# A change to a kernel

A Trainium2 kernel in raw Bass. Each change is traced through the code before it is run; then its result is given, and at the end why.

## The reference

~~~python
import numpy as np
import jax
import jax.numpy as jnp
def _softmax(x, axis=-1):
    return jax.nn.softmax(x, axis=axis)
def _gelu(x):
    return jax.nn.gelu(x, approximate=True)
def _silu(x):
    return jax.nn.silu(x)
def _sigmoid(x):
    return jax.nn.sigmoid(x)
def _layernorm(x, axis=-1, eps=1e-05):
    m = jnp.mean(x, axis=axis, keepdims=True)
    v = jnp.var(x, axis=axis, keepdims=True)
    return (x - m) / jnp.sqrt(v + eps)
def _scatter_add(tgt, idx, src, axis=0):
    return tgt.at[idx].add(src)
def _segment_sum(src, seg, n):
    return jax.ops.segment_sum(src, seg, n)
kernel_name = 'mk_rec_standalone_d1_rec_r8_8dce69'
def setup_inputs(seed: int=0):
    np.random.seed(seed)
    _w = jnp.asarray
    def _rec_inputs():
        import jax
        import jax.numpy as jnp
        _rk = jax.random.key(seed)
        r_inputs = -0.000520686 + 1.00062 * jax.random.normal(jax.random.fold_in(_rk, 1), (512, 32, 32), jnp.float32)
        return r_inputs
    r_inputs = _rec_inputs()
    def _L0_rec_setup():
        import jax, jax.numpy as jnp
        import numpy as np
        B, N, K = (256, 32, 32)
        CIN_SIZE = [128, 128]
        key = jax.random.key(seed)
        k1, k2, k3 = jax.random.split(key, 3)
        inputs = jax.random.normal(k1, (B, N, K), dtype=jnp.float32)
        W0 = jax.random.normal(k2, (N * N, CIN_SIZE[0]), dtype=jnp.float32) * 0.04
        W1 = jax.random.normal(k3, (N * CIN_SIZE[0], CIN_SIZE[1]), dtype=jnp.float32) * 0.02
        return {'inputs': inputs, 'W0': W0, 'W1': W1}
    _L0_rec_all = _L0_rec_setup()
    _L0_rec_in = {k: v for k, v in _L0_rec_all.items() if k in ('W0', 'W1')}
    del _L0_rec_all
    return {'r_inputs': r_inputs, 'L0_rec_W0': _L0_rec_in['W0'], 'L0_rec_W1': _L0_rec_in['W1']}
def reference(r_inputs, L0_rec_W0, L0_rec_W1):
    import jax
    import jax.numpy as jnp
    def _L0_rec_ref(inputs, W0, W1):
        import jax, jax.numpy as jnp
        import numpy as np
        B, N, K = (256, 32, 32)
        CIN_SIZE = [128, 128]
        b, n, k = inputs.shape
        x = inputs
        res = []
        for W in (W0, W1):
            prev = x.shape[1]
            z = jnp.einsum('bhd,bmd->bhmd', inputs, x).reshape(b, n * prev, k)
            x = jnp.einsum('bpd,pj->bjd', z, W)
            res.append(x)
        out = jnp.sum(jnp.concatenate(res, axis=1), axis=-1)
        return out
    y = _L0_rec_ref(r_inputs, L0_rec_W0, L0_rec_W1)
    return y
_drawn_inputs = setup_inputs
def setup_inputs(seed=0):
    import zlib
    import numpy as np
    out = dict(_drawn_inputs(seed))
    spreads = {}
    factors = {}
    for name, (base, spread) in spreads.items():
        noise = np.random.default_rng([zlib.crc32(name.encode()), seed]).standard_normal(out[name].shape)
        drawn = base * np.exp(spread * noise) if base else spread * noise
        out[name] = jnp.asarray(drawn.astype(out[name].dtype))
    for name, factor in factors.items():
        out[name] = (out[name] * factor).astype(out[name].dtype)
    return out
~~~

## The kernel

This version passes the check below. Parts that the changes do not touch are left out, as marked.

~~~python
from contextlib import ExitStack
import concourse.bass as bass
from concourse import mybir
F32 = mybir.dt.float32
ALU = mybir.AluOpType
ACT = mybir.ActivationFunctionType
P = 128
BATCH, FIELDS, DIMS, J = 512, 32, 32, 128
HALF, EIGHT, FOUR = FIELDS // 2, FIELDS // 4, FIELDS // 8
HALVES, BLOCKS, QUARTETS = 2, FIELDS // EIGHT, FIELDS // FOUR
GROUP_B = P // DIMS
QUAD = 4
OCT = 2 * QUAD
OCTS = BATCH // (OCT * GROUP_B)
UNIT = 2
UNITS = OCTS // UNIT
UNIT_GROUPS = UNIT * OCT
CHUNKS = 2
CHUNK_OCTS = OCTS // CHUNKS
CHUNK_B = BATCH // CHUNKS
SIDE_B = CHUNK_B // 2
QUAD_B = QUAD * GROUP_B
EXTRA = FIELDS // 2
X_COLS = FIELDS + EXTRA
SLOT_GROUPS = 8
SLOTS_EACH = FIELDS // SLOT_GROUPS
GRAM_SLOTS = 8
PIECES = QUARTETS
EXTRA_ROUNDS = 2
NEAR, EXTRA_AT = 0, PIECES
FAR = EXTRA_AT + EXTRA_ROUNDS
ACROSS = FAR + PIECES
STAGED = ACROSS + PIECES
ACROSS_ORDER = (0, 1, 4, 5, 2, 3, 6, 7)
NATURAL1, NATURAL2 = PIECES, PIECES // 2
WARM = 6
HJ = FIELDS * J
def early_kernel(nc, x_dims, w0_turned, w0_rows, w1, out):
    with ExitStack() as ctx:
        def sb(name, shape, dt=F32):
            return ctx.enter_context(nc.sbuf_tensor(name, shape, dt))
        def sem(name):
            return ctx.enter_context(nc.semaphore(name))
        x = [sb(f"x{r}", [P, UNIT_GROUPS, FIELDS]) for r in range(2)]
        xe = [sb(f"xe{r}", [P, UNIT_GROUPS, X_COLS]) for r in range(2)]
        xb = [sb(f"xb{r}", [P, GROUP_B, UNIT_GROUPS, FIELDS]) for r in range(2)]
        z1 = [sb(f"z1_{r}", [P, OCT, P]) for r in range(2)]
        z2 = [sb(f"z2_{r}", [P, OCT, P]) for r in range(2)]
        t1 = sb("t1", [P, FIELDS, CHUNK_B])
        t2 = sb("t2", [P, HALF, CHUNK_B])
        te = sb("te", [P, FIELDS, SIDE_B])
        gram = sb("gram", [P, 2, GRAM_SLOTS, SIDE_B])
        v1 = sb("v1", [P, FIELDS, J])
        v2 = sb("v2", [P, HALF, J])
        ve = sb("ve", [P, SLOTS_EACH, J])
        flip1 = sb("flip1", [P, FIELDS, J])
        flip2 = sb("flip2", [P, HALF, J])
        moved_e = sb("moved_e", [P, SLOTS_EACH, J])
        near_stage = t1[:, 0:2 * PIECES, :].rearrange("p (s h) n -> p s (h n)", s=PIECES)
        extra_stage = v2[:, 0:HALF // 2, :].rearrange("p (s h) n -> p s (h n)", s=EXTRA_ROUNDS)
        far_stage = te[:, :, :].rearrange("p (s h) n -> p s (h n)", s=PIECES)
        across_stage = flip2[:, :, :].rearrange("p (s h) n -> p s (h n)", s=PIECES // 2)
        across_flip_stage = gram[:, :, :, :].rearrange("p c k b -> p (c k) b")\
            .rearrange("p (s h) n -> p s (h n)", s=PIECES // 2)
        w1_sb = sb("w1_sb", [P, FIELDS, J])
        w0_sb = sb("w0_sb", [P, FIELDS, FIELDS])
        te_slots = w0_sb[:, :, :].rearrange("p v h -> p (v h)").rearrange("p (c k b) -> p c k b", c=2, k=SLOTS_EACH)
        w_rows_sb = sb("w_rows_sb", [P, GRAM_SLOTS, J])
        w_cross = sb("w_cross", [P, FIELDS, FIELDS])
        w_cross_flip = sb("w_cross_flip", [P, BLOCKS, FIELDS, FOUR])
        w_half = sb("w_half", [P, HALVES, EIGHT, HALF])
        w_half_flip = sb("w_half_flip", [P, HALVES, HALF, EIGHT])
        w_pairs1 = sb("w_pairs1", [P, P])
        w_pairs2 = sb("w_pairs2", [P, P])
        w_extra = sb("w_extra", [P, 2, 2, QUARTETS])
        out_sb = sb("out_sb", [P, 2, CHUNK_B])
        t1_ps = [ctx.enter_context(nc.psum_tensor(f"t1_ps{k}", [P, 512], F32)) for k in range(3)]
        t2_ps = [ctx.enter_context(nc.psum_tensor(f"t2_ps{k}", [P, 512], F32)) for k in range(2)]
        te_ps = ctx.enter_context(nc.psum_tensor("te_ps", [P, 512], F32))
        acc_ps = [ctx.enter_context(nc.psum_tensor(f"acc_ps{c}", [P, 512], F32)) for c in range(CHUNKS)]
        staged_ps = [te_ps] + t1_ps + t2_ps + [acc_ps[1]]
        natural_ps = t1_ps + t2_ps + [acc_ps[1], te_ps]
        d_row1 = nc.dram_tensor("d_row1", (P, FIELDS, J), F32, kind="Internal").ap()
        d_flip1 = nc.dram_tensor("d_flip1", (FIELDS, P, J), F32, kind="Internal").ap()
        d_row2 = nc.dram_tensor("d_row2", (P, HALF, J), F32, kind="Internal").ap()
        d_flip2 = nc.dram_tensor("d_flip2", (HALF, P, J), F32, kind="Internal").ap()
        d_square = nc.dram_tensor("d_square", (2, QUARTETS, FIELDS, J), F32, kind="Internal").ap()
        d_extra = nc.dram_tensor("d_extra", (EXTRA, FIELDS, J), F32, kind="Internal").ap()
        d_te = nc.dram_tensor("d_te", (2, X_COLS, FIELDS, SIDE_B), F32, kind="Internal").ap()
        w0_loaded = sem("w0_loaded")
        w1_loaded = [sem(f"w1_loaded{k}") for k in range(PIECES)]
        w_rows_loaded = sem("w_rows_loaded")
        x_loaded = [sem(f"x_loaded{r}") for r in range(2)]
        zeros_made = sem("zeros_made")
        w_cross_cleared = sem("w_cross_cleared")
        xb_cleared = sem("xb_cleared")
        w_cross_made = sem("w_cross_made")
        w_extra_made = sem("w_extra_made")
        w_cross_flip_made = sem("w_cross_flip_made")
        w_half_made = sem("w_half_made")
        w_pairs_made = sem("w_pairs_made")
        staged_done = sem("staged_done")
        staged_copied = sem("staged_copied")
        flips_cleared = sem("flips_cleared")
# ... lines 105 to 115 left out
        ve_added = sem("ve_added")
# ... lines 117 to 120 left out
        te_done = sem("te_done")
# ... lines 122 to 127 left out
        t_used = sem("t_used")
        acc_done = sem("acc_done")
        acc_copied = sem("acc_copied")
        out_stored = sem("out_stored")
        ze_made = sem("ze_made")
        xe_copied = sem("xe_copied")
        X_LOADS = 1 + GROUP_B
        Z1_OPS = 3
        CROSS_OPS = (1, 3, 5, 6)
        NEAR_STORES, EXTRA_STORES = 8, 4
        block = ctx.enter_context(nc.Block())
        @block.sync
        def _(sp):
            def load_x(u):
                r = u % 2
                if u >= 2:
                    sp.wait_ge(te_done, UNIT * (u - 1))
                    sp.wait_ge(xe_copied, u - 1)
                else:
                    sp.wait_ge(xb_cleared, u + 1)
                cols = slice(u * UNIT_GROUPS * FIELDS, (u + 1) * UNIT_GROUPS * FIELDS)
                sp.dma_start(x[r][:, :, :].rearrange("p g f -> p (g f)"), x_dims[:, cols]).then_inc(x_loaded[r], 16)
                for b in range(GROUP_B):
                    rows = slice(b * DIMS, (b + 1) * DIMS)
                    sp.dma_start(xb[r][rows, b, :, :].rearrange("p g f -> p (g f)"), x_dims[rows, cols])\
                        .then_inc(x_loaded[r], 16)
            def load_w1(k):
                rows = slice(k * FOUR, (k + 1) * FOUR)
                sp.dma_start(w1_sb[:, rows, :], w1[:, rows, :]).then_inc(w1_loaded[k], 16)
            near_rows = d_row1[0:64, :, :].rearrange("(n r) h j -> n (r h) j", n=QUARTETS)
            near_flips = d_flip1[:, 0:64, :].rearrange("h (n r) j -> h n (r j)", n=QUARTETS)
            def near_cells(v, w, width=1):
                return near_stage[v * FIELDS:P, :, w * J:(w + width) * J]
            def clear_flips():
                sp.wait_ge(xb_cleared, 1)
                zeros = xb[0][0:FIELDS, 1:3, :, :].rearrange("p b g f -> p (b g f)").rearrange("p (n j) -> p n j", j=J)
                for r in (3, 6):
                    sp.dma_start(near_flips[:, :, r * J:(r + 1) * J], zeros).then_inc(flips_cleared, 16)
            def store_near_rows():
                sp.wait_ge(staged_copied, EXTRA_AT)
                for w, v, r in ((0, 1, 0), (1, 1, 3), (2, 2, 6)):
                    count = (FOUR - v) * FIELDS
                    target = near_rows[:, r * FIELDS:r * FIELDS + count, :].rearrange("n p j -> p n j")
                    sp.dma_start(target, near_cells(v, w)).then_inc(near_stored, 16)
            def store_near_flips():
                for v, w, r in ((0, 1, 0), (1, 2, 4), (2, 3, 7)):
                    count = FOUR - w
                    sp.dma_start(near_flips[:, :, r * J:(r + count) * J],
                                 near_cells(v, w, count)[0:FIELDS, :, :]).then_inc(near_stored, 16)
            def store_squares():
                for c, v in enumerate((0, 3)):
                    sp.dma_start(d_square[c].rearrange("n h j -> h n j"), near_cells(v, v)[0:FIELDS, :, :])\
                        .then_inc(near_stored, 16)
            def store_far(k):
                q, upper = divmod(k, 2)
                rows = slice(64 + q * 16, 80 + q * 16)
                sp.wait_ge(staged_copied, FAR + k + 1)
                if upper:
                    target = d_flip1[:, rows, :].rearrange("h (v w) j -> h v (w j)", v=FOUR)
                    sp.dma_start(target, far_stage[:, k, :]).then_inc(far_stored, 16)
                else:
                    target = d_row1[rows, :, :].rearrange("(w v) h j -> (v h) w j", w=FOUR)
                    sp.dma_start(target, far_stage[:, k, :].rearrange("p (w j) -> p w j", j=J)).then_inc(far_stored, 16)
            def store_across(half):
                sp.wait_ge(staged_copied, ACROSS + 2 * half + 2)
                target = d_row2[half * 64:(half + 1) * 64, :, :].rearrange("(w v) h j -> (v h) w j", v=EIGHT)
                cells = across_stage[:, 2 * half:2 * half + 2, :].rearrange("p s (w j) -> p (s w) j", j=J)
                sp.dma_start(target, cells).then_inc(across_stored, 16)
            def store_across_flips(half):
                sp.wait_ge(staged_copied, ACROSS + PIECES // 2 + 2 * half + 2)
                target = d_flip2[:, half * 64:(half + 1) * 64, :].rearrange("h (v w) j -> h v (w j)", v=EIGHT)
                cells = across_flip_stage[:, 2 * half:2 * half + 2, :].rearrange("p s n -> p (s n)")
                sp.dma_start(target, cells).then_inc(across_flip_stored, 16)
            def store_extra():
                sp.wait_ge(staged_copied, EXTRA_AT + EXTRA_ROUNDS)
                for c in range(4):
                    target = d_extra.rearrange("e (r c k) j -> e r c (k j)", r=EXTRA_ROUNDS, c=4)[:, :, c, :]
                    sp.dma_start(target, extra_stage[c * 32:c * 32 + EXTRA, :, :]).then_inc(extra_stored, 16)
            def load_extra():
                sp.wait_ge(extra_stored, 16 * EXTRA_STORES)
                sp.wait_ge(near_stored, 16 * NEAR_STORES)
                sp.dma_start(ve[:, :, :].rearrange("p h j -> p (h j)"),
                             d_extra.rearrange("e (s k) j -> (e s) (k j)", s=SLOT_GROUPS)).then_inc(ve_loaded, 16)
                sp.dma_start(moved_e[:, :, :].rearrange("p h j -> p (h j)"),
                             d_square.rearrange("c n (s k) j -> (c n s) (k j)", s=SLOT_GROUPS)).then_inc(ve_loaded, 16)
            def load_rows1():
                sp.wait_ge(near_stored, 16 * NEAR_STORES)
                sp.wait_ge(far_stored, 16 * PIECES)
                sp.dma_start(v1[:, :, :].rearrange("p h j -> p (h j)"), d_row1.rearrange("r h j -> r (h j)"))\
                    .then_inc(moved1_loaded, 16)
            def load_flips1():
                sp.wait_ge(near_stored, 16 * NEAR_STORES)
                sp.wait_ge(far_stored, 16 * PIECES)
                sp.wait_ge(flips_cleared, 16 * 2)
                sp.dma_start(flip1[:, :, :], d_flip1.rearrange("h r j -> r h j")).then_inc(moved1_loaded, 16)
            def load_rows2():
                sp.wait_ge(across_stored, 16 * HALVES)
                sp.wait_ge(extra_stored, 16 * EXTRA_STORES)
                sp.dma_start(v2[:, :, :].rearrange("p h j -> p (h j)"), d_row2.rearrange("r h j -> r (h j)"))\
                    .then_inc(moved2_loaded, 16)
            def load_flips2():
                sp.wait_ge(across_flip_stored, 16 * HALVES)
                sp.wait_ge(across_stored, 16 * HALVES)
                sp.dma_start(flip2[:, :, :], d_flip2.rearrange("h r j -> r h j")).then_inc(moved2_loaded, 16)
            def store_te(c):
                sp.wait_ge(te_copied, CHUNK_OCTS * (c + 1))
                for side in range(2):
                    rows = slice(side * 64, side * 64 + X_COLS)
                    sp.dma_start(d_te[side].rearrange("e h b -> e (h b)"),
                                 te[rows, :, :].rearrange("p h b -> p (h b)")).then_inc(te_stored, 16)
                sp.wait_ge(te_stored, 32 * (c + 1))
                if c > 0:
                    sp.wait_ge(acc_done, c)
                R = FIELDS * SIDE_B
                S = X_COLS * R
                slots = bass.AP(d_te.tensor, d_te.offset + FIELDS * R,
                                [[SLOTS_EACH * SIDE_B, P], [S, 2], [1, SLOTS_EACH * SIDE_B]])
                sp.dma_start(te_slots.rearrange("p c k b -> p c (k b)"), slots)\
                    .then_inc(te_slots_loaded, 16)
                grams = bass.AP(d_te.tensor, d_te.offset,
                                [[GRAM_SLOTS * SIDE_B, P], [S, 2], [1, GRAM_SLOTS * SIDE_B]])
                sp.dma_start(gram[:, :, :, :].rearrange("p c k b -> p c (k b)"), grams).then_inc(gram_loaded, 16)
            def store_out(c):
                sp.wait_ge(acc_copied, c + 1)
                cols = slice(c * CHUNK_B, (c + 1) * CHUNK_B)
                sp.dma_start(out[J:2 * J, cols], out_sb[:, 0, :]).then_inc(out_stored, 16)
                sp.dma_start(out[0:J, cols], out_sb[:, 1, :]).then_inc(out_stored, 16)
            sp.dma_start(w0_sb[:, :, :].rearrange("p v h -> p (v h)"), w0_turned).then_inc(w0_loaded, 16)
            for k in range(PIECES):
                load_w1(k)
# ... lines 258 to 265 left out
            load_rows1()
            for half in range(HALVES):
                store_across(half)
            for half in range(HALVES):
                store_across_flips(half)
            store_extra()
            load_extra()
            load_x(2)
            load_flips1()
            load_x(3)
            load_rows2()
            load_flips2()
            sp.dma_start(w_rows_sb[:, :, :].rearrange("p k j -> p (k j)"), w0_rows).then_inc(w_rows_loaded, 16)
            load_x(4)
            store_te(0)
            for u in range(5, UNITS):
                load_x(u)
            store_out(0)
            store_te(1)
            store_out(1)
            sp.wait_ge(out_stored, 32 * CHUNKS)
        @block.gpsimd
        def _(pool):
            pool.memset(out_sb[:, :, :], 0.0).then_inc(zeros_made, 1)
            for q in range(BLOCKS):
                own = slice(q * EIGHT, (q + 1) * EIGHT)
                pool.memset(w_cross[:, own, own], 0.0).then_inc(w_cross_cleared, 1)
            for r in range(2):
                pool.memset(xb[r][:, :, :, :], 0.0).then_inc(xb_cleared, 1)
            for u in range(UNITS):
                pool.wait_ge(x_loaded[u % 2], 16 * X_LOADS * (u // 2 + 1))
                if u >= 2:
                    pool.wait_ge(te_done, UNIT * (u - 1))
                pool.tensor_copy(xe[u % 2][:, :, 0:FIELDS], x[u % 2][:, :, :]).then_inc(xe_copied, 1)
        @block.vector
        def _(dve):
            turned = w0_sb[:, :, :].rearrange("p v h -> p h v")
            def cross_weights():
                dve.wait_ge(w0_loaded, 16)
                for q in range(BLOCKS):
                    own = slice(q * EIGHT, (q + 1) * EIGHT)
                    for others in (slice(0, q * EIGHT), slice((q + 1) * EIGHT, FIELDS)):
                        if others.start < others.stop:
                            dve.tensor_tensor(w_cross[:, own, others], w0_sb[:, own, others], turned[:, own, others],
                                              ALU.add).then_inc(w_cross_made, 1)
            def cross_flip_weights():
                dve.wait_ge(w_cross_cleared, BLOCKS)
                dve.wait_ge(w_cross_made, CROSS_OPS[-1])
                lower = w_cross[:, :, :].rearrange("p (q v) h -> p q h v", q=BLOCKS)[:, :, :, 0:FOUR]
                dve.tensor_copy(w_cross_flip[:, :, :, :], lower).then_inc(w_cross_flip_made, 1)
            def half_weights():
                for n in range(HALVES):
                    v, h = n * HALF, slice((1 - n) * HALF, (2 - n) * HALF)
                    lower, upper = slice(v, v + EIGHT), slice(v + EIGHT, v + HALF)
                    dve.tensor_tensor(w_half[:, n, :, :], w0_sb[:, upper, h], turned[:, upper, h], ALU.add)\
                        .then_inc(w_half_made, 1)
                    dve.tensor_tensor(w_half_flip[:, n, :, :], w0_sb[:, h, lower], turned[:, h, lower], ALU.add)\
                        .then_inc(w_half_made, 1)
            def view(of, first, second, dims):
                steps = [[a * FIELDS + b, n] for n, a, b in dims]
                start = of[:, first, second:second + 1]
                return bass.AP(start.tensor, start.offset, [list(start.ap[0])] + steps)
            def both(target, u, v, dims):
                flipped = [(n, b, a) for n, a, b in dims]
                return dve.tensor_tensor(target, view(w0_sb, u, v, dims), view(w0_sb, v, u, flipped), ALU.add)
            def extra_weights():
                for copy in range(2):
                    dve.tensor_copy(w_extra[:, copy, :, :], view(w0_sb, 0, 0, [(2, 3, 3), (8, 4, 4)]))\
                        .then_inc(w_extra_made, 1)
            def pair_weights():
# ... lines 336 to 338 left out
                for r, u in ((3, 1), (6, 2)):
                    dve.tensor_copy(near[:, :, r], view(w0_sb, u, u, [(8, 4, 4)])).then_inc(w_pairs_made, 1)
                both(w_pairs1[:, 64:128].rearrange("p (n i m) -> p n i m", n=4, i=4), 0, 4,
                     [(4, 8, 8), (4, 1, 0), (4, 0, 1)]).then_inc(w_pairs_made, 1)
                both(w_pairs2[:, :].rearrange("p (n i m) -> p n i m", n=2, i=8), 0, 8,
                     [(2, 16, 16), (8, 1, 0), (8, 0, 1)]).then_inc(w_pairs_made, 1)
            def products(o):
                u, r = o // UNIT, o % 2
                groups = slice((o % UNIT) * OCT, (o % UNIT + 1) * OCT)
                xs = x[u % 2][:, groups, :].rearrange("p g f -> p (g f)")
                if o % UNIT == 0:
                    dve.wait_ge(x_loaded[u % 2], 16 * X_LOADS * (u // 2 + 1))
                if o >= 2:
                    dve.wait_ge(t1_done, 2 * (o - 1))
                    dve.wait_ge(t2_done, o - 1)
                four = xs.rearrange("p (g n i) -> p g n i", g=OCT, i=4)
                near = z1[r][:, :, 0:64].rearrange("p g (n r) -> p g n r", n=QUARTETS)
                shape = [P, OCT, QUARTETS, 2, 3]
                dve.tensor_tensor(near[:, :, :, 0:6].rearrange("p g n (u v) -> p g n u v", u=2),
                                  four[:, :, :, 0:2].unsqueeze(4).broadcast_to(shape),
                                  four[:, :, :, 1:4].unsqueeze(3).broadcast_to(shape), ALU.mult).then_inc(z1_made, 1)
                shape = [P, OCT, QUARTETS, 2]
                dve.tensor_tensor(near[:, :, :, 6:8], four[:, :, :, 2:3].broadcast_to(shape), four[:, :, :, 2:4], ALU.mult)\
                    .then_inc(z1_made, 1)
                eight = xs.rearrange("p (g n i) -> p g n i", g=OCT, i=8)
                shape = [P, OCT, 4, 4, 4]
                dve.tensor_tensor(z1[r][:, :, 64:128].rearrange("p g (n i m) -> p g n i m", n=4, i=4),
                                  eight[:, :, :, 0:4].unsqueeze(4).broadcast_to(shape),
                                  eight[:, :, :, 4:8].unsqueeze(3).broadcast_to(shape), ALU.mult).then_inc(z1_made, 1)
                half = xs.rearrange("p (g n i) -> p g n i", g=OCT, i=16)
                shape = [P, OCT, 2, 8, 8]
                dve.tensor_tensor(z2[r][:, :, :].rearrange("p g (n i m) -> p g n i m", n=2, i=8),
                                  half[:, :, :, 0:8].unsqueeze(4).broadcast_to(shape),
                                  half[:, :, :, 8:16].unsqueeze(3).broadcast_to(shape), ALU.mult).then_inc(z2_made, 1)
                corners = xs.rearrange("p (g n i) -> p g i n", g=OCT, i=4)[:, :, 0:4:3, :]
                dve.tensor_tensor(xe[u % 2][:, groups, FIELDS:X_COLS].rearrange("p g (c n) -> p g c n", c=2),
                                  corners, corners, ALU.mult).then_inc(ze_made, 1)
            def add_extra():
                dve.wait_ge(ve_loaded, 16 * 2)
                dve.tensor_tensor(ve[:, :, :], ve[:, :, :], moved_e[:, :, :], ALU.add).then_inc(ve_added, 1)
            def v_piece(n, flipped):
                of = (flip1 if flipped else v1) if n < NATURAL1 else (flip2 if flipped else v2)
                k = n if n < NATURAL1 else n - NATURAL1
                return of[:, k * FOUR:(k + 1) * FOUR, :].rearrange("p h j -> p (h j)")
            def add_natural(n):
                if n == 0:
                    dve.wait_ge(moved1_loaded, 16 * 2)
                if n == NATURAL1:
                    dve.wait_ge(moved2_loaded, 16 * 2)
                dve.wait_ge(natural_done, n + 1)
                dve.tensor_tensor(v_piece(n, False), natural_ps[n % len(natural_ps)][:, :], v_piece(n, False), ALU.add)\
                    .then_inc(natural_added, 1)
            def add_flipped(n):
                dve.wait_ge(natural_added, n + 1)
                dve.tensor_tensor(v_piece(n, False), v_piece(n, False), v_piece(n, True), ALU.add).then_inc(v_added, 1)
            cross_weights()
            extra_weights()
            cross_flip_weights()
            half_weights()
            pair_weights()
            products(0)
            products(1)
# ... lines 401 to 412 left out
        def _(act):
            def copy_staged(i):
                act.wait_ge(staged_done, i + 1)
                if i < EXTRA_AT:
                    target = near_stage[:, i, :]
                elif i < FAR:
                    target = extra_stage[:, i - EXTRA_AT, :]
                elif i < ACROSS:
                    target = far_stage[:, i - FAR, :]
                elif i < ACROSS + PIECES // 2:
                    target = across_stage[:, i - ACROSS, :]
                else:
                    target = across_flip_stage[:, i - ACROSS - PIECES // 2, :]
                act.activation(target, staged_ps[i % len(staged_ps)][:, :], ACT.Copy).then_inc(staged_copied, 1)
            def copy_t1(o, side):
                quad = 2 * o + side
                at = side * SIDE_B + (o % CHUNK_OCTS) * QUAD_B
                act.wait_ge(t1_done, quad + 1)
                if quad == 0:
                    act.wait_ge(near_stored, 16 * NEAR_STORES)
                act.activation(t1[:, :, at:at + QUAD_B], t1_ps[quad % 3][:, :].rearrange("p (b h) -> p h b", h=FIELDS),
                               ACT.Copy).then_inc(t1_copied, 1)
            def copy_t2(o):
                at = (o % CHUNK_OCTS) * QUAD_B
                act.wait_ge(t2_done, o + 1)
                target = t2[:, :, :].rearrange("p s (c b) -> p s c b", c=2)[:, :, :, at:at + QUAD_B]
                act.activation(target, t2_ps[o % 2][:, :].rearrange("p (c b s) -> p s c b", c=2, s=HALF), ACT.Copy)\
                    .then_inc(t2_copied, 1)
            def copy_te(o):
                at = (o % CHUNK_OCTS) * QUAD_B
                act.wait_ge(te_done, o + 1)
                if o == 0:
                    act.wait_ge(far_stored, 16 * PIECES)
                act.activation(te[:, :, at:at + QUAD_B], te_ps[:, :].rearrange("p (b h) -> p h b", h=FIELDS),
                               ACT.Copy).then_inc(te_copied, 1)
            def copy_acc(c):
                act.wait_ge(acc_done, c + 1)
                if c > 0:
                    act.wait_ge(out_stored, 32 * c)
                act.activation(out_sb[:, :, :].rearrange("p k b -> p (k b)"), acc_ps[c][:, :], ACT.Copy).then_inc(acc_copied, 1)
            for i in range(STAGED):
                copy_staged(i)
            for o in range(OCTS):
                c = o // CHUNK_OCTS
                if c > 0 and o % CHUNK_OCTS == 0:
                    act.wait_ge(t_used, c)
                    act.wait_ge(te_stored, 32 * c)
                copy_t1(o, 0)
                copy_t1(o, 1)
                copy_t2(o)
                copy_te(o)
                if c > 0 and o % CHUNK_OCTS == 0:
                    copy_acc(c - 1)
            copy_acc(CHUNKS - 1)
        @block.tensor
        def _(pe):
            def w1_piece(k):
                return w1_sb[:, k * FOUR:(k + 1) * FOUR, :].rearrange("p h j -> p (h j)")
            def staged_bank(i):
                if i >= len(staged_ps):
                    pe.wait_ge(staged_copied, i - len(staged_ps) + 1)
                return staged_ps[i % len(staged_ps)]
            def natural_bank(n):
                if n >= len(natural_ps):
                    pe.wait_ge(natural_added, n - len(natural_ps) + 1)
                if natural_ps[n % len(natural_ps)] is te_ps:
                    pe.wait_ge(te_copied, CHUNK_OCTS)
                return natural_ps[n % len(natural_ps)]
            def staged_out(bank):
                last = max(i for i in range(STAGED) if staged_ps[i % len(staged_ps)] is bank)
                pe.wait_ge(staged_copied, last + 1)
            def warm_up():
                zeros = out_sb[:, :, :].rearrange("p k b -> p (k b)")
                pe.wait_ge(zeros_made, 1)
                for n in range(WARM):
                    pe.matmul(acc_ps[0][:, 0:CHUNK_B], zeros[:, 0:P], zeros[:, 0:CHUNK_B], start=True, stop=True)
            def near_products():
                pe.wait_ge(w_cross_cleared, BLOCKS)
                for k in range(PIECES):
                    pe.wait_ge(w_cross_made, CROSS_OPS[k // 2])
                    pe.wait_ge(w1_loaded[k], 16)
                    pe.matmul(staged_bank(NEAR + k)[:, :], w_cross[:, k * FOUR:(k + 1) * FOUR, :], w1_piece(k), start=True, stop=True)\
                        .then_inc(staged_done, 1)
            def extra_products():
                pe.wait_ge(w_extra_made, 2)
                for e in range(EXTRA_ROUNDS):
                    bank = staged_bank(EXTRA_AT + e)
                    for c in range(4):
                        last = pe.matmul(bank[c * 32:(c + 1) * 32, :], w_extra[:, :, :, :].rearrange("p k c n -> p (k c n)"),
                                         w1_piece(e * 4 + c), start=True, stop=True, tile_position=(0, c * 32))
                    last.then_inc(staged_done, 1)
            def far_products():
                pe.wait_ge(w_cross_flip_made, 1)
                for k in range(PIECES):
                    q, upper = divmod(k, 2)
                    weights = w_cross_flip[:, q, :, :] if upper else w_cross[:, (k + 1) * FOUR:(k + 2) * FOUR, :]
                    pe.matmul(staged_bank(FAR + k)[:, :], weights, w1_piece(k), start=True, stop=True)\
                        .then_inc(staged_done, 1)
            def across_products():
                pe.wait_ge(w_half_made, 2 * HALVES)
                for n, k in enumerate(ACROSS_ORDER):
                    half, upper = k // 4, k // 2 % 2
                    weights = w_half_flip[:, half, :, :] if upper else w_half[:, half, :, :]
                    pe.matmul(staged_bank(ACROSS + n)[:, :], weights, w1_piece(k),
                              start=True, stop=True).then_inc(staged_done, 1)
            def natural_products():
                pe.wait_ge(w_pairs_made, 7)
# ... lines 520 to 524 left out
                for n in range(NATURAL1, NATURAL1 + NATURAL2):
                    bank = natural_bank(n)
                    k = n - NATURAL1
                    pe.matmul(bank[0:64, :], w_pairs2[:, 0:64], w1_piece(NATURAL2 + k), start=True, stop=True,
                              tile_position=(0, 0))
                    pe.matmul(bank[64:128, :], w_pairs2[:, 64:128], w1_piece(k), start=True, stop=True,
                              tile_position=(0, 64)).then_inc(natural_done, 1)
            def cubes(o):
                u, r = o // UNIT, o % 2
                first = (o % UNIT) * OCT
                if o % UNIT == 0:
                    pe.wait_ge(x_loaded[u % 2], 16 * X_LOADS * (u // 2 + 1))
                pe.wait_ge(z1_made, Z1_OPS * (o + 1))
                for side in range(2):
                    quad = 2 * o + side
                    if quad >= 3:
                        pe.wait_ge(t1_copied, quad - 2)
                    else:
                        staged_out(t1_ps[quad])
                    for i in range(QUAD):
                        g = side * QUAD + i
                        last = pe.matmul(t1_ps[quad % 3][:, i * P:(i + 1) * P], z1[r][:, g, :], xb[u % 2][:, :, first + g, :],
                                         start=True, stop=True)
                    last.then_inc(t1_done, 1)
                pe.wait_ge(z2_made, o + 1)
                if o >= 2:
                    pe.wait_ge(t2_copied, o - 1)
                else:
                    staged_out(t2_ps[o])
                for g in range(OCT):
                    cols = slice(g * 64, (g + 1) * 64)
                    pe.matmul(t2_ps[r][0:64, cols], z2[r][:, g, 0:64], xb[u % 2][:, :, first + g, HALF:FIELDS],
                              start=True, stop=True, tile_position=(0, 0))
                    last = pe.matmul(t2_ps[r][64:128, cols], z2[r][:, g, 64:128], xb[u % 2][:, :, first + g, 0:HALF],
                                     start=True, stop=True, tile_position=(0, 64))
                last.then_inc(t2_done, 1)
                pe.wait_ge(ze_made, o + 1)
                pe.wait_ge(xe_copied, u + 1)
                if o >= 1:
                    pe.wait_ge(te_copied, o)
                else:
                    staged_out(te_ps)
                for i in range(QUAD):
                    for side in range(2):
                        g = side * QUAD + i
                        last = pe.matmul(te_ps[side * 64:side * 64 + X_COLS, i * P:(i + 1) * P], xe[u % 2][:, first + g, :],
                                         xb[u % 2][:, :, first + g, :], start=True, stop=True, tile_position=(0, side * 64))
                last.then_inc(te_done, 1)
            def output(c):
                pe.wait_ge(t1_copied, 2 * CHUNK_OCTS * (c + 1))
                pe.wait_ge(t2_copied, CHUNK_OCTS * (c + 1))
                cube, square = acc_ps[c][:, 0:CHUNK_B], acc_ps[c][:, CHUNK_B:2 * CHUNK_B]
                for h in range(FIELDS):
                    if c == 0 and h % FOUR == 0:
                        pe.wait_ge(v_added, h // FOUR + 1)
                    pe.matmul(cube, v1[:, h, :], t1[:, h, :], start=(h == 0), stop=False)
                for s in range(HALF):
                    if c == 0 and s % FOUR == 0:
                        pe.wait_ge(v_added, NATURAL1 + s // FOUR + 1)
                    last = pe.matmul(cube, v2[:, s, :], t2[:, s, :], start=False, stop=False)
                last.then_inc(t_used, 1)
                pe.wait_ge(te_slots_loaded, 16 * (c + 1))
                if c == 0:
                    pe.wait_ge(ve_added, 1)
                    pe.wait_ge(w_rows_loaded, 16)
                for s in range(SLOTS_EACH):
                    pe.matmul(cube, ve[:, s, :], te_slots[:, :, s, :], start=False, stop=(s == SLOTS_EACH - 1))
                pe.wait_ge(gram_loaded, 16 * (c + 1))
                for s in range(GRAM_SLOTS):
                    last = pe.matmul(square, w_rows_sb[:, s, :], gram[:, :, s, :],
                                     start=(s == 0), stop=(s == GRAM_SLOTS - 1))
                last.then_inc(acc_done, 1)
            warm_up()
            near_products()
# ... lines 599 to 608 left out
def kernel(r_inputs, L0_rec_W0, L0_rec_W1):
# ... lines 610 to 615 left out
    arrays = {
        "x_dims": by_dim.reshape(P, -1),
        "w0_turned": w0.T,
        "w0_rows": w0.reshape(P, GRAM_SLOTS * J),
        "w1": np.asarray(L0_rec_W1).reshape(FIELDS, P, J).transpose(1, 0, 2),
    }
    arrays = {name: np.ascontiguousarray(a) for name, a in arrays.items()}
    nc = bacc.Bacc("TRN2", target_bir_lowering=False, num_devices=1)
    args = [nc.dram_tensor(name, a.shape, F32, kind="ExternalInput").ap() for name, a in arrays.items()]
    out = nc.dram_tensor("out", (2 * J, BATCH), F32, kind="ExternalOutput").ap()
    early_kernel(nc, *args, out)
    result = run_bass_kernel_spmd(nc, [arrays], core_ids=[0])
    return np.ascontiguousarray(result.results[0]["out"].T)
~~~

## The check

Each version is built for the chip and then run in the instruction-level simulator with its race detector on. The run must end, and the outputs must be finite and agree with the reference within bounds. A version can fail by a data race, a semaphore race, a deadlock, NaN or inf, wrong values, a read of memory that it has not written, or a refusal by the build. The simulator fills memory that was never written with NaN and refuses most reads of bytes that still belong to an earlier tile.

## Change 1, to the kernel above

~~~diff
--- before.py
+++ after.py
@@ -12,9 +12,8 @@
 QUAD = 4
 OCT = 2 * QUAD
 OCTS = BATCH // (OCT * GROUP_B)
-UNIT = 2
-UNITS = OCTS // UNIT
-UNIT_GROUPS = UNIT * OCT
+X_PARTS = 4
+PART_OCTS = OCTS // X_PARTS
 CHUNKS = 2
 CHUNK_OCTS = OCTS // CHUNKS
 CHUNK_B = BATCH // CHUNKS
@@ -35,15 +34,15 @@
 NATURAL1, NATURAL2 = PIECES, PIECES // 2
 WARM = 6
 HJ = FIELDS * J
-def early_kernel(nc, x_dims, w0_turned, w0_rows, w1, out):
+def resident_kernel(nc, x_dims, w0_turned, w0_rows, w1, out):
     with ExitStack() as ctx:
         def sb(name, shape, dt=F32):
             return ctx.enter_context(nc.sbuf_tensor(name, shape, dt))
         def sem(name):
             return ctx.enter_context(nc.semaphore(name))
-        x = [sb(f"x{r}", [P, UNIT_GROUPS, FIELDS]) for r in range(2)]
-        xe = [sb(f"xe{r}", [P, UNIT_GROUPS, X_COLS]) for r in range(2)]
-        xb = [sb(f"xb{r}", [P, GROUP_B, UNIT_GROUPS, FIELDS]) for r in range(2)]
+        x = sb("x", [P, OCTS * OCT, FIELDS])
+        xe = [sb(f"xe{r}", [P, OCT, X_COLS]) for r in range(2)]
+        xb = [sb(f"xb{r}", [P, GROUP_B, OCT, FIELDS]) for r in range(2)]
         z1 = [sb(f"z1_{r}", [P, OCT, P]) for r in range(2)]
         z2 = [sb(f"z2_{r}", [P, OCT, P]) for r in range(2)]
         t1 = sb("t1", [P, FIELDS, CHUNK_B])
@@ -55,7 +54,6 @@
         ve = sb("ve", [P, SLOTS_EACH, J])
         flip1 = sb("flip1", [P, FIELDS, J])
         flip2 = sb("flip2", [P, HALF, J])
-        moved_e = sb("moved_e", [P, SLOTS_EACH, J])
         near_stage = t1[:, 0:2 * PIECES, :].rearrange("p (s h) n -> p s (h n)", s=PIECES)
         extra_stage = v2[:, 0:HALF // 2, :].rearrange("p (s h) n -> p s (h n)", s=EXTRA_ROUNDS)
         far_stage = te[:, :, :].rearrange("p (s h) n -> p s (h n)", s=PIECES)
@@ -67,6 +65,7 @@
         te_slots = w0_sb[:, :, :].rearrange("p v h -> p (v h)").rearrange("p (c k b) -> p c k b", c=2, k=SLOTS_EACH)
         w_rows_sb = sb("w_rows_sb", [P, GRAM_SLOTS, J])
         w_cross = sb("w_cross", [P, FIELDS, FIELDS])
+        moved_e = w_cross[:, 0:HALF, :].rearrange("p v h -> p (v h)").rearrange("p (k j) -> p k j", j=J)
         w_cross_flip = sb("w_cross_flip", [P, BLOCKS, FIELDS, FOUR])
         w_half = sb("w_half", [P, HALVES, EIGHT, HALF])
         w_half_flip = sb("w_half_flip", [P, HALVES, HALF, EIGHT])
@@ -90,7 +89,7 @@
         w0_loaded = sem("w0_loaded")
         w1_loaded = [sem(f"w1_loaded{k}") for k in range(PIECES)]
         w_rows_loaded = sem("w_rows_loaded")
-        x_loaded = [sem(f"x_loaded{r}") for r in range(2)]
+        x_loaded = [sem(f"x_loaded{n}") for n in range(X_PARTS)]
         zeros_made = sem("zeros_made")
         w_cross_cleared = sem("w_cross_cleared")
         xb_cleared = sem("xb_cleared")
@@ -131,26 +130,17 @@
         out_stored = sem("out_stored")
         ze_made = sem("ze_made")
         xe_copied = sem("xe_copied")
-        X_LOADS = 1 + GROUP_B
+        xb_made = sem("xb_made")
         Z1_OPS = 3
         CROSS_OPS = (1, 3, 5, 6)
         NEAR_STORES, EXTRA_STORES = 8, 4
         block = ctx.enter_context(nc.Block())
         @block.sync
         def _(sp):
-            def load_x(u):
-                r = u % 2
-                if u >= 2:
-                    sp.wait_ge(te_done, UNIT * (u - 1))
-                    sp.wait_ge(xe_copied, u - 1)
-                else:
-                    sp.wait_ge(xb_cleared, u + 1)
-                cols = slice(u * UNIT_GROUPS * FIELDS, (u + 1) * UNIT_GROUPS * FIELDS)
-                sp.dma_start(x[r][:, :, :].rearrange("p g f -> p (g f)"), x_dims[:, cols]).then_inc(x_loaded[r], 16)
-                for b in range(GROUP_B):
-                    rows = slice(b * DIMS, (b + 1) * DIMS)
-                    sp.dma_start(xb[r][rows, b, :, :].rearrange("p g f -> p (g f)"), x_dims[rows, cols])\
-                        .then_inc(x_loaded[r], 16)
+            def load_x(n):
+                groups = slice(n * PART_OCTS * OCT, (n + 1) * PART_OCTS * OCT)
+                cols = slice(groups.start * FIELDS, groups.stop * FIELDS)
+                sp.dma_start(x[:, groups, :].rearrange("p g f -> p (g f)"), x_dims[:, cols]).then_inc(x_loaded[n], 16)
             def load_w1(k):
                 rows = slice(k * FOUR, (k + 1) * FOUR)
                 sp.dma_start(w1_sb[:, rows, :], w1[:, rows, :]).then_inc(w1_loaded[k], 16)
@@ -162,7 +152,9 @@
                 sp.wait_ge(xb_cleared, 1)
                 zeros = xb[0][0:FIELDS, 1:3, :, :].rearrange("p b g f -> p (b g f)").rearrange("p (n j) -> p n j", j=J)
                 for r in (3, 6):
-                    sp.dma_start(near_flips[:, :, r * J:(r + 1) * J], zeros).then_inc(flips_cleared, 16)
+                    for n in range(2):
+                        half = slice(n * 4, (n + 1) * 4)
+                        sp.dma_start(near_flips[:, half, r * J:(r + 1) * J], zeros).then_inc(flips_cleared, 16)
             def store_near_rows():
                 sp.wait_ge(staged_copied, EXTRA_AT)
                 for w, v, r in ((0, 1, 0), (1, 1, 3), (2, 2, 6)):
@@ -208,7 +200,7 @@
                 sp.wait_ge(near_stored, 16 * NEAR_STORES)
                 sp.dma_start(ve[:, :, :].rearrange("p h j -> p (h j)"),
                              d_extra.rearrange("e (s k) j -> (e s) (k j)", s=SLOT_GROUPS)).then_inc(ve_loaded, 16)
-                sp.dma_start(moved_e[:, :, :].rearrange("p h j -> p (h j)"),
+                sp.dma_start(moved_e.rearrange("p h j -> p (h j)"),
                              d_square.rearrange("c n (s k) j -> (c n s) (k j)", s=SLOT_GROUPS)).then_inc(ve_loaded, 16)
             def load_rows1():
                 sp.wait_ge(near_stored, 16 * NEAR_STORES)
@@ -218,7 +210,7 @@
             def load_flips1():
                 sp.wait_ge(near_stored, 16 * NEAR_STORES)
                 sp.wait_ge(far_stored, 16 * PIECES)
-                sp.wait_ge(flips_cleared, 16 * 2)
+                sp.wait_ge(flips_cleared, 16 * 4)
                 sp.dma_start(flip1[:, :, :], d_flip1.rearrange("h r j -> r h j")).then_inc(moved1_loaded, 16)
             def load_rows2():
                 sp.wait_ge(across_stored, 16 * HALVES)
@@ -269,17 +261,14 @@
             for half in range(HALVES):
                 store_across_flips(half)
             store_extra()
+            load_flips1()
             load_extra()
-            load_x(2)
-            load_flips1()
-            load_x(3)
             load_rows2()
             load_flips2()
             sp.dma_start(w_rows_sb[:, :, :].rearrange("p k j -> p (k j)"), w0_rows).then_inc(w_rows_loaded, 16)
-            load_x(4)
+            for n in range(2, X_PARTS):
+                load_x(n)
             store_te(0)
-            for u in range(5, UNITS):
-                load_x(u)
             store_out(0)
             store_te(1)
             store_out(1)
@@ -292,11 +281,17 @@
                 pool.memset(w_cross[:, own, own], 0.0).then_inc(w_cross_cleared, 1)
             for r in range(2):
                 pool.memset(xb[r][:, :, :, :], 0.0).then_inc(xb_cleared, 1)
-            for u in range(UNITS):
-                pool.wait_ge(x_loaded[u % 2], 16 * X_LOADS * (u // 2 + 1))
-                if u >= 2:
-                    pool.wait_ge(te_done, UNIT * (u - 1))
-                pool.tensor_copy(xe[u % 2][:, :, 0:FIELDS], x[u % 2][:, :, :]).then_inc(xe_copied, 1)
+            for o in range(OCTS):
+                r = o % 2
+                groups = slice(o * OCT, (o + 1) * OCT)
+                if o % PART_OCTS == 0:
+                    pool.wait_ge(x_loaded[o // PART_OCTS], 16)
+                if o >= 2:
+                    pool.wait_ge(te_done, o - 1)
+                for b in range(GROUP_B):
+                    rows = slice(b * DIMS, (b + 1) * DIMS)
+                    pool.tensor_copy(xb[r][rows, b, :, :], x[rows, groups, :]).then_inc(xb_made, 1)
+                pool.tensor_copy(xe[r][:, :, 0:FIELDS], x[:, groups, :]).then_inc(xe_copied, 1)
         @block.vector
         def _(dve):
             turned = w0_sb[:, :, :].rearrange("p v h -> p h v")
@@ -343,11 +338,10 @@
                 both(w_pairs2[:, :].rearrange("p (n i m) -> p n i m", n=2, i=8), 0, 8,
                      [(2, 16, 16), (8, 1, 0), (8, 0, 1)]).then_inc(w_pairs_made, 1)
             def products(o):
-                u, r = o // UNIT, o % 2
-                groups = slice((o % UNIT) * OCT, (o % UNIT + 1) * OCT)
-                xs = x[u % 2][:, groups, :].rearrange("p g f -> p (g f)")
-                if o % UNIT == 0:
-                    dve.wait_ge(x_loaded[u % 2], 16 * X_LOADS * (u // 2 + 1))
+                r = o % 2
+                xs = x[:, o * OCT:(o + 1) * OCT, :].rearrange("p g f -> p (g f)")
+                if o % PART_OCTS == 0:
+                    dve.wait_ge(x_loaded[o // PART_OCTS], 16)
                 if o >= 2:
                     dve.wait_ge(t1_done, 2 * (o - 1))
                     dve.wait_ge(t2_done, o - 1)
@@ -371,11 +365,13 @@
                                   half[:, :, :, 0:8].unsqueeze(4).broadcast_to(shape),
                                   half[:, :, :, 8:16].unsqueeze(3).broadcast_to(shape), ALU.mult).then_inc(z2_made, 1)
                 corners = xs.rearrange("p (g n i) -> p g i n", g=OCT, i=4)[:, :, 0:4:3, :]
-                dve.tensor_tensor(xe[u % 2][:, groups, FIELDS:X_COLS].rearrange("p g (c n) -> p g c n", c=2),
+                if o >= 2:
+                    dve.wait_ge(te_done, o - 1)
+                dve.tensor_tensor(xe[r][:, :, FIELDS:X_COLS].rearrange("p g (c n) -> p g c n", c=2),
                                   corners, corners, ALU.mult).then_inc(ze_made, 1)
             def add_extra():
                 dve.wait_ge(ve_loaded, 16 * 2)
-                dve.tensor_tensor(ve[:, :, :], ve[:, :, :], moved_e[:, :, :], ALU.add).then_inc(ve_added, 1)
+                dve.tensor_tensor(ve[:, :, :], ve[:, :, :], moved_e, ALU.add).then_inc(ve_added, 1)
             def v_piece(n, flipped):
                 of = (flip1 if flipped else v1) if n < NATURAL1 else (flip2 if flipped else v2)
                 k = n if n < NATURAL1 else n - NATURAL1
@@ -530,10 +526,8 @@
                     pe.matmul(bank[64:128, :], w_pairs2[:, 64:128], w1_piece(k), start=True, stop=True,
                               tile_position=(0, 64)).then_inc(natural_done, 1)
             def cubes(o):
-                u, r = o // UNIT, o % 2
-                first = (o % UNIT) * OCT
-                if o % UNIT == 0:
-                    pe.wait_ge(x_loaded[u % 2], 16 * X_LOADS * (u // 2 + 1))
+                r = o % 2
+                pe.wait_ge(xb_made, GROUP_B * (o + 1))
                 pe.wait_ge(z1_made, Z1_OPS * (o + 1))
                 for side in range(2):
                     quad = 2 * o + side
@@ -543,7 +537,7 @@
                         staged_out(t1_ps[quad])
                     for i in range(QUAD):
                         g = side * QUAD + i
-                        last = pe.matmul(t1_ps[quad % 3][:, i * P:(i + 1) * P], z1[r][:, g, :], xb[u % 2][:, :, first + g, :],
+                        last = pe.matmul(t1_ps[quad % 3][:, i * P:(i + 1) * P], z1[r][:, g, :], xb[r][:, :, g, :],
                                          start=True, stop=True)
                     last.then_inc(t1_done, 1)
                 pe.wait_ge(z2_made, o + 1)
@@ -553,13 +547,13 @@
                     staged_out(t2_ps[o])
                 for g in range(OCT):
                     cols = slice(g * 64, (g + 1) * 64)
-                    pe.matmul(t2_ps[r][0:64, cols], z2[r][:, g, 0:64], xb[u % 2][:, :, first + g, HALF:FIELDS],
+                    pe.matmul(t2_ps[r][0:64, cols], z2[r][:, g, 0:64], xb[r][:, :, g, HALF:FIELDS],
                               start=True, stop=True, tile_position=(0, 0))
-                    last = pe.matmul(t2_ps[r][64:128, cols], z2[r][:, g, 64:128], xb[u % 2][:, :, first + g, 0:HALF],
+                    last = pe.matmul(t2_ps[r][64:128, cols], z2[r][:, g, 64:128], xb[r][:, :, g, 0:HALF],
                                      start=True, stop=True, tile_position=(0, 64))
                 last.then_inc(t2_done, 1)
                 pe.wait_ge(ze_made, o + 1)
-                pe.wait_ge(xe_copied, u + 1)
+                pe.wait_ge(xe_copied, o + 1)
                 if o >= 1:
                     pe.wait_ge(te_copied, o)
                 else:
@@ -567,8 +561,8 @@
                 for i in range(QUAD):
                     for side in range(2):
                         g = side * QUAD + i
-                        last = pe.matmul(te_ps[side * 64:side * 64 + X_COLS, i * P:(i + 1) * P], xe[u % 2][:, first + g, :],
-                                         xb[u % 2][:, :, first + g, :], start=True, stop=True, tile_position=(0, side * 64))
+                        last = pe.matmul(te_ps[side * 64:side * 64 + X_COLS, i * P:(i + 1) * P], xe[r][:, g, :],
+                                         xb[r][:, :, g, :], start=True, stop=True, tile_position=(0, side * 64))
                 last.then_inc(te_done, 1)
             def output(c):
                 pe.wait_ge(t1_copied, 2 * CHUNK_OCTS * (c + 1))
@@ -623,6 +617,6 @@
     nc = bacc.Bacc("TRN2", target_bir_lowering=False, num_devices=1)
     args = [nc.dram_tensor(name, a.shape, F32, kind="ExternalInput").ap() for name, a in arrays.items()]
     out = nc.dram_tensor("out", (2 * J, BATCH), F32, kind="ExternalOutput").ap()
-    early_kernel(nc, *args, out)
+    resident_kernel(nc, *args, out)
     result = run_bass_kernel_spmd(nc, [arrays], core_ids=[0])
     return np.ascontiguousarray(result.results[0]["out"].T)
~~~

### Trace

1. The diff, in order.
- Constants: UNIT goes; X_PARTS = 4, PART_OCTS = 16/4 = 4.
- Buffers: `x` becomes one [P, 128, 32] tile; `xe` is 2 × [P, 8, 48]; `xb` is 2 × [P, 4, 8, 32]; `moved_e` becomes a view of `w_cross[:, 0:16, :]`.
- Semaphores: `x_loaded` goes from 2 to 4; `xb_made` is new.
- `load_x(n)`: one DMA, no waits.
- `clear_flips`: four DMAs instead of two; `load_flips1` waits 64.
- SP order: `load_flips1` before `load_extra`; `load_x(2)` and `load_x(3)` after the row-weight load; no loads after `store_te(0)`.
- Pool: per oct, four copies into `xb` and one into `xe`.
- DVE `products`: new indices, new `te_done` wait before the corner write.
- PE `cubes`: waits `xb_made` and `xe_copied` per oct, reads `xb[r][:, :, g, :]`.

2. Space, per partition. Before: x 4096 + xe 6144 + xb 16384 + moved_e 2048 = 28672 bytes. After: x 128·32·4 = 16384, xe 3072, xb 8192, in all 27648. The total falls by 1024 bytes.

3. Does the x load cover every column once? `groups = slice(n*32, (n+1)*32)`, cols n·1024 to (n+1)·1024. Parts 0 to 3 end at 4096 = 128·32, the width of `x_dims`. Parts 2 and 3 are issued in printed lines. The calls for parts 0 and 1 lie in left-out lines 258 to 265, where the old first two calls also must have been. `x` is never rewritten, so for `x` the removed `te_done` and `xe_copied` waits on SP protected nothing that remains.

4. The removed block also carried `sp.wait_ge(xb_cleared, u + 1)`. What now orders the `xb` memsets before the copies? Both are Pool instructions: memset xb[0], memset xb[1], then `pool.wait_ge(x_loaded[0], 16)`, then copies into `xb[r][rows, b]`. The wait no longer implies the memset is complete. The Trainium skill (GPSIMD Engine Reference) warns that consecutive Pool instructions are no barrier between Q7 cores. It also says that core k owns partitions 16k to 16k+15 and starts instruction N+1 only after its share of N. A memset and a copy that overlap in partitions 32b to 32b+31 run on the same two cores, so the overwrite follows the clear per partition. No byte is written by two different cores. How the detector treats same-engine overwrites is not stated, so a small risk stays.

5. Does PE see the zeros off the diagonal? `cubes(0)` waits `xb_made` ≥ 4, `cubes(1)` ≥ 8. Per that same page an instruction completes when all eight cores have signalled, idle ones included, and each core reaches a copy only after its own memset share. The count therefore lies after both memsets on all partitions.

6. Reuse of `xb[r]` and `xe[r]`. At o = 2 Pool waits `te_done` ≥ 1, at o = 9 ≥ 8, at o = 15 ≥ 14: each says cubes(o−2) ended its last matmul. The t1 and t2 matmuls that read `xb` come earlier on PE, whose matmuls complete in program order. DVE's corner columns 32 to 47 have the matching `dve.wait_ge(te_done, o - 1)`, and Pool writes columns 0 to 31, so the writers are disjoint. PE then waits `ze_made` ≥ o+1 and `xe_copied` ≥ o+1. Closed.

7. Layout of `xb`. Old DMA put x rows 32b to 32b+31 into block b on the same partitions; the copy does that too, with start partitions 0, 32, 64, 96 and shape [32, 8, 32] on both sides. Both operands are SBUF, which Pool may use. PE's operand is [128, 4, 32] at group g, 128 columns, as before.

8. `clear_flips`. `xb[0][0:32, 1:3]` now holds 2·8·32 = 512 elements, hence [32, 4, 128]; targets `near_flips[:, 0:4, …]` and `[:, 4:8, …]` match. Two r values by two halves give four increments of 16, and `load_flips1` waits 64. Could Pool spoil the zeros while the DMA reads? On partitions 0 to 31 Pool writes block 0 only; blocks 1 and 2 are written at partitions 32 to 95. The bytes stay zero, and the DMA still waits `xb_cleared` ≥ 1.

9. `moved_e` over `w_cross[:, 0:16, :]`: 16·32 = 512 = 4·128, a legal regroup. Who still reads those rows when the DMA lands? Near matmuls read rows 4k to 4k+3. Far matmuls with even k read rows 4(k+1) on, so k = 0 and 2 read rows 4–7 and 12–15. The DVE copy into `w_cross_flip` reads rows too. `load_extra` itself waits only for extra and near stores, which does not cover far index 12.

10. That suspicion meets the SP order: `load_rows1()` stands before it and waits `far_stored` ≥ 128. Those stores wait `staged_copied` up to 18, thus all near and far matmuls are done; the odd far ones waited `w_cross_flip_made`, so the DVE copy is done as well. The Pool clears and DVE sums precede through the near waits. Printed `both` calls use `w0_sb`; lines 336 to 338 are left out. `add_extra` waits both loads, 32. Closed on printed lines.

11. Deadlock? DVE's new wait at products(o) needs te of oct o−2, on the same `cubes` call whose t2 it already awaited. That te needs `xe_copied` ≥ o−1 (Pool, not dependent on DVE), `ze_made` ≥ o−1 (earlier DVE work), and `te_copied` from ACT for earlier octs. No cycle. For o = 8 the load of part 2 sits before `store_te(0)`, so SP is not waiting on `te_copied` then. `load_rows2` and `load_flips2` wait only for staged stores. Natural n = 6 takes `te_ps` after `te_copied` ≥ 8; the order at left-out lines 401 to 412 and 599 to 608 is not altered by the diff.

12. Moving `load_flips1` ahead of `load_extra` writes `flip1`, which has no other user; `moved1_loaded` stays at 32.

13. Weighing: no printed line gives a certain fault. The riskiest new access is the Pool copy over freshly cleared `xb`; it closes by Pool's per-partition core order and by `pe.wait_ge(xb_made, GROUP_B * (o + 1))`. Second is `moved_e` on `w_cross`, closed by `sp.wait_ge(far_stored, 16 * PIECES)` in `load_rows1`. A pass is forecast, with a data race on `xb` as the residual risk.

Verdict before the run: it passes the check (chance of passing: 77 in 100).

### Result

The version failed with a data race.

~~~text
RaceCondition: Single-core race (core 0)
WRITE(xb0) without proper synchronization with prior op WRITE(xb0) which is Pool instruction #10, but this WRITE is only synchronized with Pool instructions through #4.
Prior Instruction I-153 :  PL Memset out=[dt.float32@xb0_set:[[1024, 128], [1, 1024]]] mode=Const constant=0  update:S[xb_cleared]++1
Current Instruction I-156 :  PL TensorCopy wait:S[x_loaded0]>=16 out=[dt.float32@xb0_set:[[1024, 32], [1, 256]]] in=[dt.float32@x_set:[[4096, 32], [1, 256]]]  update:S[xb_made]++1
~~~

## Trying a fix

The message pairs Pool instruction #10, the memset I-153 of all 128 partitions of `xb0`, with copy I-156, a 32-partition write into `xb0` that waits only for `x_loaded0` at 16. With that wait Pool is still ordered only through #4. Before the change, `load_x` waited `xb_cleared` at `u + 1` before filling `xb`. The change drops this wait and moves the filling to Pool with none in its place. Step 4 names the pair but dismisses it. Q7 cores are counted from the operand's start partition, so the copy at partition 32 runs on other cores than the memset uses there, and a late clear can erase copied data. The second memset and the o = 1 copies have the same slip. A repair must put both clears before the copies; one wait for 2 ahead of the loop covers both buffers.

~~~diff
--- before.py
+++ after.py
@@ -282,4 +282,5 @@
             for r in range(2):
                 pool.memset(xb[r][:, :, :, :], 0.0).then_inc(xb_cleared, 1)
+            pool.wait_ge(xb_cleared, 2)
             for o in range(OCTS):
                 r = o % 2
~~~

The two memsets give `xb_cleared` exactly 2, so the wait ends and every copy follows both clears. PE inherits that order through `xb_made`. Later refills of `xb` and `xe` wait `te_done`, which PE raises after its waits for the earlier copies. No space or other count changes. Both increments come from Pool before the wait, so it cannot deadlock. What remains is a second race hidden by the first, perhaps at `moved_e` on `w_cross` or in left-out lines. Chance of passing: 88 in 100.

The patched version failed with a data race.

~~~text
RaceCondition: Serialization hazard (Pool instruction with Q7 core 0 reading SBUF partitions 32-47 then Pool instruction with Q7 core 2 reading SBUF partitions 32-47): the earlier instruction is Pool instruction #13 and engine Pool is only synchronized with Pool instructions through #11 when the current instruction issues; two Q7 cores both reading, or both writing, the same 16 SBUF partitions at the same time can corrupt data and hang the Pool engine (seen on trn2 hardware). Make the Pool engine wait for the earlier instruction's completion before it issues the current one.
Earlier instruction:
I-158 :  PL TensorCopy out=[dt.float32@xb0_set+33024:[[1024, 32], [1, 256]]] in=[dt.float32@x_set+131072:[[4096, 32], [1, 256]]]  update:S[xb_made]++1
Current instruction:
[cut]
~~~

### A second try, on top of the first

The first fault is gone: Pool is now ordered through #11, the second `xb` memset. A hazard it hid shows next. I-158, #13, is the b = 1 copy: its source offset 131072 is 32 rows of 4096, so it starts at partition 32 and core 0 reads partitions 32-47. The current instruction is cut; core 2 on those partitions fits the 128-partition copy into `xe[r]`, counted from partition 0. The four `xb` copies use disjoint partitions among themselves, and each b keeps its cores from oct to oct. The hazard returns in the other direction: the next oct's `xb` copies follow the `xe` copy, and `te_done` at `o - 1` covers that copy only through oct o - 2. A repair must hold Pool at both changes of core layout: for `xb_made` before the `xe` copy, and for `xe_copied` before the next oct's `xb` copies.

~~~diff
--- before.py
+++ after.py
@@ -290,7 +290,10 @@
                 if o >= 2:
                     pool.wait_ge(te_done, o - 1)
+                if o >= 1:
+                    pool.wait_ge(xe_copied, o)
                 for b in range(GROUP_B):
                     rows = slice(b * DIMS, (b + 1) * DIMS)
                     pool.tensor_copy(xb[r][rows, b, :, :], x[rows, groups, :]).then_inc(xb_made, 1)
+                pool.wait_ge(xb_made, GROUP_B * (o + 1))
                 pool.tensor_copy(xe[r][:, :, 0:FIELDS], x[:, groups, :]).then_inc(xe_copied, 1)
         @block.vector
~~~

Before the `xe` copy of oct o, Pool has issued `GROUP_B * (o + 1)` increments of `xb_made`; before the `xb` copies of oct o it has issued o of `xe_copied`. Both waits can therefore end without another engine, and all later increments are ordered after them. Each change between 32-partition and 128-partition copies is then separated, from oct 0 to 15. No bytes are added. A race elsewhere, such as at `moved_e`, could still be hidden, but the printed waits cover it. Chance of passing: 89 in 100.

The patched version passed the check.

The last run confirms that both races are gone in the check; the patched version was not run on a chip. The waits cure the faults: both clears finish before the first copy, and Pool waits at each change between its 32-partition copies into `xb` and its 128-partition copy into `xe`. Among the four `xb` copies of an oct the start partition also changes, but these copies share no partitions and need no wait. The patch gives up overlap between each oct's `xb` copies and the `xe` copies on either side. The change otherwise stays whole. No run tested the two second-try waits singly.

## Why change 1 failed

The first rule is the message's: a Pool write must be synchronized with an earlier Pool write of the same bytes, and issue order on Pool does not count as that. The Trainium skill (GPSIMD Engine Reference) gives a ground where the cores differ: consecutive Pool instructions are no barrier between the Q7 cores. Before the change, `sp.wait_ge(xb_cleared, u + 1)` ordered the DMA writes after the clears.

The second rule concerns cores, not bytes: two Q7 cores must not both read, or both write, the same 16 SBUF partitions at the same time, even at different addresses. Before the change no Pool copy started above partition 0, so a group of 16 partitions always met the same core.

A chip can be harmed, though this was not run. For b = 1, 2, 3 cores counted from the copy's start (0 and 1) write partitions that other cores clear, so a late clear can erase copied data. The b = 0 pair falls on the same cores. By its message, the second hazard can corrupt data and hang the Pool engine.

The trace in hindsight. Step 4 went wrong: "A memset and a copy that overlap in partitions 32b to 32b+31 run on the same two cores". It applied the map 16k to 16k+15, the case of start 0, to operands that start at 32, 64 and 96. There the clear uses cores 2 to 7 and the copy uses cores 0 and 1. The step had already noticed that `sp.wait_ge(xb_cleared, u + 1)` is removed and that the `x_loaded` wait no longer implies a finished clear; no printed Pool line of the failing version waits for `xb_cleared`. It also left the checker's treatment as a small risk. The first reported pair is b = 0, since neither operand of I-156 carries an offset. There the step's core claim is right, so that claim did not satisfy the detector even there.

Step 7 listed the start partitions 0, 32, 64 and 96 but drew nothing from them about cores. Step 6 closed the reuse of `xb[r]` and `xe[r]` by bytes alone, which does not cover the core hazard between the `xb` copies and the full-width `xe` copy. The patched version needed waits on `xb_made` and `xe_copied` for that.

Step 5 may hold for completion, but does not show that the copied bytes survived the clear. Step 13 repeats step 4's closure, and its "no printed line gives a certain fault" is false. Step 12 says `flip1` "has no other user"; `add_flipped` reads it through `v_piece`, after the `moved1_loaded` wait in `add_natural`, so the reordering it allows is still safe. Step 11 calls `xe_copied` "not dependent on DVE". From o = 2 on, the Pool copy waits `te_done`, which PE raises only after `ze_made` from DVE. That is an earlier oct, so its finding of no cycle stands. The byte totals of step 2 recount correctly.

To carry over. When writes by DMA become Pool instructions that overwrite a region another Pool instruction cleared, look for an explicit drain of Pool or a wait that orders them after the clear's completion, the wait either on the clear's own semaphore or on one raised only after it. Count the Q7 cores from each operand's start partition before claiming that two instructions use the same cores, and do so for neighbouring Pool instructions that share partitions even when they share no bytes.
